# A change to a kernel

A Trainium2 kernel in raw Bass. Each change is traced through the code before it is run; then its result is given, and at the end why.

## The inputs

From the reference program:

~~~python
kernel_name = 'mk_gps_d2_gnn_r8_0c73e1'
~~~

The reference program's inputs, by name, type and shape:

~~~text
x: float32 [6250, 256]
src: int32 [200000]
dst: int32 [200000]
L0_gnn_W: float32 [256, 64]
L0_gnn_b: float32 [64]
L0_gnn_a_src: float32 [4, 64]
L0_gnn_a_dst: float32 [4, 64]
L0_mix_w_qkv: float32 [768, 256, 5]
L0_mix_bn_gamma: float32 [768]
L0_mix_bn_beta: float32 [768]
L0_mix_w_dw: float32 [768, 1, 5]
L0_mix_w_pw: float32 [768, 32, 1]
L0_mix_w_res: float32 [256, 512, 1]
L0_mix_b_res: float32 [256]
L0_ffn_Wg: float32 [256, 8]
L0_ffn_bg: float32 [8]
L0_ffn_bias: float32 [8]
L0_ffn_W1: float32 [8, 256, 512]
L0_ffn_b1: float32 [8, 512]
L0_ffn_W2: float32 [8, 512, 256]
L0_ffn_b2: float32 [8, 256]
L1_gnn_W: float32 [256, 256]
L1_gnn_attn_fc: float32 [4, 128]
L1_gnn_ln_gamma: float32 [256]
L1_gnn_ln_beta: float32 [256]
L1_gnn_ffn_w: float32 [256, 256]
L1_gnn_ffn_b: float32 [256]
L1_mix_Wqkv: float32 [256, 768]
L1_mix_Wproj: float32 [256, 256]
L1_mix_bproj: float32 [256]
L1_mix_ln_g: float32 [256]
L1_mix_ln_b: float32 [256]
L1_mix_Wg1: float32 [256, 64]
L1_mix_bg1: float32 [64]
L1_mix_Wg2: float32 [64, 256]
L1_mix_bg2: float32 [256]
L1_ffn_Wr: float32 [256, 8]
L1_ffn_br: float32 [8]
L1_ffn_W1: float32 [8, 256, 256]
L1_ffn_b1: float32 [8, 256]
L1_ffn_g1: float32 [8, 256]
L1_ffn_be1: float32 [8, 256]
L1_ffn_m1: float32 [8, 256]
L1_ffn_v1: float32 [8, 256]
L1_ffn_W2: float32 [8, 256, 256]
L1_ffn_b2: float32 [8, 256]
L1_ffn_g2: float32 [8, 256]
L1_ffn_be2: float32 [8, 256]
L1_ffn_m2: float32 [8, 256]
L1_ffn_v2: float32 [8, 256]
L1_ffn_Wo: float32 [8, 256, 256]
L1_ffn_bo: float32 [8, 256]
~~~

## The kernel

This version passes the check below. Parts that the changes do not touch are left out, as marked.

~~~python
import math
import numpy as np
import concourse.bass as bass
from concourse import mybir
from contextlib import ExitStack, contextmanager
F32 = mybir.dt.float32
BF16 = mybir.dt.bfloat16
I32 = mybir.dt.int32
U32 = mybir.dt.uint32
ALU = mybir.AluOpType
ACT = mybir.ActivationFunctionType
AX = mybir.AxisListType
ds = bass.ds
P = 128
N = 6250
NT = -(-N // P)
LAST = N - (NT - 1) * P
# ... lines 18 to 21 left out
KT = 8
STEP_RING = 4
# ... lines 24 to 27 left out
D = 256
NTP = NT + NT % 2
NPAD = NTP * P
HALF2 = NTP // 2
# ... lines 32 to 40 left out
    def __init__(self, eng, sem, per=0, turn=None):
        self.eng, self.sem, self.n, self.per, self.turn = eng, sem, 0, per, turn
# ... lines 43 to 68 left out
def stage_constants(nc, g, ctx):
    def sb(name, shape, dt=F32):
        return ctx.enter_context(nc.sbuf_tensor(name, shape, dt))
# ... lines 72 to 74 left out
    g.before = sb("before", [P, P])
# ... lines 76 to 79 left out
    with stage(nc) as own:
        made = own.enter_context(semaphore(nc, "iotas_made"))
        chain = own.enter_context(semaphore(nc, "const_chain"))
        with nc.Block() as block:
            @block.gpsimd
            def _(pool):
                nc.gpsimd.iota(g.iota_row[:, :], pattern=[[1, P]], base=0, channel_multiplier=0,
                               allow_small_or_imprecise_dtypes=True).then_inc(made, 1)
                nc.gpsimd.iota(g.lane[:, :], pattern=[[0, 1]], base=0, channel_multiplier=1,
                               allow_small_or_imprecise_dtypes=True).then_inc(made, 1)
                nc.gpsimd.memset(g.ones[:, :], 1.0).then_inc(made, 1)
            @block.vector
            def _(dve):
                dve.wait_ge(made, 3)
                nc.vector.tensor_scalar(g.ident[:, :], g.iota_row[:, :], g.lane[:, :], None, ALU.is_equal)
                nc.vector.tensor_scalar(g.ident_h[:, :], g.iota_row[:, :], g.lane[:, :], None, ALU.is_equal)
                nc.vector.memset(g.never[:, :], -BIG)
                nc.vector.tensor_scalar(g.before[:, :], g.iota_row[:, :], g.lane[:, :], None, ALU.is_gt)
# ... lines 98 to 104 left out
def stage_sort(nc, g, x, src, dst, ctx, slots_in):
    def sbp(name, shape, dt=F32):
        return ctx.enter_context(nc.sbuf_tensor(name, shape, dt))
# ... lines 108 to 127 left out
    with stage(nc) as own:
        def sb(name, shape, dt=F32):
            return own.enter_context(nc.sbuf_tensor(name, shape, dt))
        def sem(name):
            return own.enter_context(semaphore(nc, name))
# ... lines 133 to 148 left out
        padded = sb("padded", [P, NT, 2], I32)
        pad_key = sb("pad_key", [P, NT, 2], I32)
# ... lines 151 to 153 left out
        ps = own.enter_context(nc.psum_tensor("ps_keys", [P, 4, 512], F32))
# ... lines 155 to 157 left out
        ps_t = own.enter_context(nc.psum_tensor("ps_ends", [P, 512], F32))
        ps_b = own.enter_context(nc.psum_tensor("ps_pairs", [P, 2, 512], F32))
        cleared, loaded, iotas, counted = sem("last_cleared"), sem("edges_loaded"), sem("sort_iotas"), sem("blocks_counted")
# ... lines 161 to 166 stand in the diff
        turned = [sem("low_turned"), sem("high_turned")]
        kept = [sem("low_kept"), sem("high_kept")]
        at = [0, 0]
# ... lines 170 to 172 left out
        with nc.Block() as block:
            @block.sync
            def _(sp):
                sp.wait_ge(cleared, 2)
                sp.dma_start(srcs[:, 0:EC], src[0:EC * P].rearrange("(p j) -> p j", p=P)).then_inc(loaded, 16)
                sp.dma_start(dsts[:, 0:EC], dst[0:EC * P].rearrange("(p j) -> p j", p=P)).then_inc(loaded, 16)
                sp.dma_start(srcs[0:ER, EC:EJ], src[EC * P:E].rearrange("(p j) -> p j", j=1)).then_inc(loaded, 16)
                sp.dma_start(dsts[0:ER, EC:EJ], dst[EC * P:E].rearrange("(p j) -> p j", j=1)).then_inc(loaded, 16)
# ... lines 181 to 190 stand in the diff
                    sp.dma_start(g.row_list.rearrange("i (k n) -> (i k) n", n=P)[g0 * P:g1 * P, :].rearrange("(q p) n -> p q n", p=P),
                                 rows_t[:, g0:g1, :]).then_inc(list_out, 16)
                sp.wait_ge(list_out, 16 * len(LISTS))
            @block.gpsimd
            def _(pool):
                nc.gpsimd.iota(edge_of[:, :], pattern=[[-P, NT]], base=1 - P, channel_multiplier=0,
                               allow_small_or_imprecise_dtypes=True).then_inc(iotas, 1)
                nc.gpsimd.iota(lane_i[:, :], pattern=[[0, 1]], base=0, channel_multiplier=1).then_inc(iotas, 1)
                nc.gpsimd.iota(pad_no[:, :, :], pattern=[[0, NT], [P, 2]], base=0, channel_multiplier=1,
                               allow_small_or_imprecise_dtypes=True).then_inc(iotas, 1)
                nc.gpsimd.iota(padded[:, :, :], pattern=[[1, NT], [0, 2]], base=0, channel_multiplier=0).then_inc(iotas, 1)
# ... lines 202 to 207 stand in the diff
                act.wait_ge(loaded, 64)
                act.wait_ge(signed, 1)
                for b in range(NT):
# ... lines 211 to 215 left out
                for n, (what, k, _) in enumerate(steps):
                    for h in range(2):
                        to = keys[now[h]]
                        for c, (g0, g1) in enumerate(CHUNKS[h]):
                            lo, hi = g0 * P, g1 * P
                            act.wait_ge(turned[h], 2 * n + c + 1)
                            of = ps[:, 2 * h + c, 0:hi - lo]
# ... lines 223 to 268 left out
            def _(dve):
# ... lines 270 to 273 left out
                def exchange(of, to, lo, hi, bit):
                    step, n = 1 << bit, hi - lo
                    whole = n // (2 * step) * (2 * step)
# ... lines 277 to 316 left out
                def finish(h):
                    phase[h] += 1
                    dve.sem_inc(done[h], 1)
                def ready(h):
# ... lines 321 to 329 left out
                nc.vector.memset(dsts[:, EC:EJ], NPAD - 1).then_inc(cleared, 1)
# ... lines 331 to 364 left out
                for k in range(8, TOP + 1):
                    if k == TOP:
                        ready(0)
                        ready(1)
                        of, to = keys[now[0]], keys[1 - now[0]]
# ... lines 370 to 385 left out
                of, other = keys[now[0]][:, :].bitcast(I32), keys[1 - now[0]][:, :].bitcast(I32)
# ... lines 387 to 397 left out
def stage_aggregate(nc, g, tag, table, width, shared, rows, row_list, acc, top, guest):
    STEPS = TILES // KT
    TURNS = STEPS // STEP_RING
# ... lines 401 to 405 left out
    with stage(nc) as own:
        def sb(name, shape, dt=F32):
            return own.enter_context(nc.sbuf_tensor(name + tag, shape, dt))
        def sem(name):
            return own.enter_context(semaphore(nc, name + tag))
        got = sb("got", [P, STEP_RING, KT, width])
# ... lines 412 to 433 left out
        summed, added, chain, cleared = sem("summed"), sem("added"), sem("z_chain"), sem("acc_cleared")
# ... lines 435 to 437 left out
        block = own.enter_context(nc.Block())
# ... lines 439 to 446 left out
        def all_turns(eng, one_turn):
# ... lines 448 to 475 left out
        def _(sp):
            def load(turn, r, first):
                i = turn * STEP_RING + r
                if not (first and r < SPREAD_RING):
                    sp.wait_ge(hot_t_ready, i - (SPREAD_RING - 1))
                sp.dma_start(spread[:, r % SPREAD_RING, :], row_list[ds(i, 1), :].to_broadcast([P, KT * P])).then_inc(spread_in[r % SPREAD_RING], 16)
            def one_turn(turn, first, last):
                for r in range(STEP_RING):
                    load(turn, r, first)
                    guest.load(sp, turn, r)
            all_turns(sp, one_turn)
# ... lines 487 to 547 left out
        def _(dve):
# ... lines 549 to 625 left out
            def score_parts():
                link = Chain(dve, parted)
                of = rows[:, :].rearrange("p (t c) -> p t c", c=8)
# ... lines 629 to 651 left out
def stage_lower(nc, g, tag, acc):
    with stage(nc) as own:
        low = own.enter_context(nc.sbuf_tensor("low" + tag, [P, NT, 4], F32))
        chain = own.enter_context(semaphore(nc, "lower_chain" + tag))
        with nc.Block() as block:
            @block.vector
            def _(dve):
                link = Chain(dve, chain)
                sums = acc[:, :].rearrange("p (t w) -> p t w", w=AW)[:, 0:NT, 256:AW]
                bounds = g.rows[:, :].rearrange("p (t c) -> p t c", c=8)[:, 0:NT, 4:8]
                link(nc.vector.tensor_scalar(low[:, :, :], sums, LEAST, LOWER, ALU.is_lt, ALU.mult))
                nc.vector.tensor_tensor(bounds, bounds, low[:, :, :], ALU.subtract)
def aggregate_passes(nc, g, tag, table, width, shared, acc, top, guest):
    _, passes = nc.values_load_multi_w_load_instructions(g.passes[0:1, 0:1], min_val=1, max_val=MOST_PASSES)
# ... lines 666 to 670 left out
def stage_ln_stats(nc, g, tag, eps=1e-5, source=None):
# ... lines 672 to 675 left out
    with stage(nc) as own:
        def sem(name):
            return own.enter_context(semaphore(nc, name + tag))
        stats = own.enter_context(nc.sbuf_tensor("stats" + tag, [P, NTP * 6], F32))
        sd = own.enter_context(nc.sbuf_tensor("sd" + tag, [P, NTP], F32))
        got, spread, chain, rooted = sem("stat_got"), sem("spread"), sem("stat_chain"), sem("rooted")
# ... lines 682 to 701 left out
            def _(act):
                act.wait_ge(spread, 1)
                nc.scalar.activation(sd[:, :], sd[:, :], ACT.Sqrt).then_inc(rooted, 1)
def stage_l0_gnn_table(nc, g, w, w_t, b, a_src, a_dst, table):
    with stage(nc) as own:
        def sb(name, shape, dt=F32):
            return own.enter_context(nc.sbuf_tensor(name, shape, dt))
        def sem(name):
            return own.enter_context(semaphore(nc, name))
# ... lines 711 to 717 left out
        bias = sb("bias_bc", [P, 72])
# ... lines 719 to 727 left out
        row = sb("row0", [P, NTP, 72])
# ... lines 729 to 733 left out
        loaded, chain, prepared, biased = sem("w0_loaded"), sem("f0_chain"), sem("w0_prepared"), sem("b0_ready")
# ... lines 735 to 780 left out
            def _(pool):
                pool.wait_ge(maxes, 1)
                nc.gpsimd.partition_all_reduce(allmax[:, :], colmax[:, :], P, bass.bass_isa.ReduceOp.max).then_inc(reduced, 1)
# ... lines 784 to 889 left out
        def sb(name, shape, dt=F32):
            return own.enter_context(nc.sbuf_tensor(name, shape, dt))
        def sem(name):
            return own.enter_context(semaphore(nc, name))
# ... lines 894 to 899 left out
        loaded, made, seen, chain, root = sem("wq_loaded"), sem("bn_h"), sem("bn_seen"), sem("bn_chain"), sem("bn_root")
        laid, bd0 = sem("mix_laid"), sem("bd_zero")
        own.enter_context(nc.allow_non_contiguous_dma(reason="per channel columns"))
# ... lines 903 to 920 left out
            def _(pool):
                nc.gpsimd.memset(bd[:, :, :], 0.0).then_inc(bd0, 1)
# ... lines 923 to 938 left out
            def _(act):
                act.wait_ge(root, 1)
                nc.scalar.activation(tmp[:, :], tmp[:, :], ACT.Sqrt).then_inc(root, 1)
# ... lines 942 to 962 left out
class BallMix:
# ... lines 964 to 969 left out
    def enter(self, own):
        nc = self.nc
        def sb(name, shape, dt=F32):
            return own.enter_context(nc.sbuf_tensor(name, shape, dt))
        def sem(name):
            return own.enter_context(semaphore(nc, name))
        self.xin = sb("mix_xin", [P, 2, P])
# ... lines 977 to 991 left out
        self.banks = own.enter_context(nc.psum_tensor("ps_mix", [P, 3, 512], F32))
# ... lines 993 to 1005 left out
    def load(self, sp, turn, r):
        if r == 0 and self.has(turn):
            if self.later_than(turn, 1):
                sp.wait_ge(self.h_made, turn * 2)
            sp.dma_start(self.xin[:, :, :], self.mix.f_t[ds(turn, 1), :, :, :].rearrange("o p c n -> (o p) c n")).then_inc(self.x_in, 16)
    def tensor(self, pe, turn, r):
        nc, A, B, C = self.nc, self.banks[:, 0, :], self.banks[:, 1, :], self.banks[:, 2, :]
# ... lines 1013 to 1151 left out
def stage_l0_join(nc, g, x, mix, acc):
# ... lines 1153 to 1155 left out
    with stage(nc) as own:
        def sem(name):
            return own.enter_context(semaphore(nc, name))
        def sb(name, shape):
            return own.enter_context(nc.sbuf_tensor(name, shape, F32))
# ... lines 1161 to 1166 left out
        ft_ready, sq, edge, back, told = sem("ft_ready"), sem("ft_sq"), sem("x_edge"), sem("x_back"), sem("x_told")
        with nc.Block() as block:
            @block.sync
            def _(sp):
                half = NT // 2
                sp.dma_start(x2[:, 0:half, :], x[0:half * P, :].rearrange("(t p) d -> p t d", p=P)).then_inc(back, 16)
                sp.dma_start(x2[:, half:NT - 1, :], x[half * P:(NT - 1) * P, :].rearrange("(t p) d -> p t d", p=P)).then_inc(back, 16)
                sp.wait_ge(edge, 1)
                sp.dma_start(x2[0:LAST, NT - 1, :], x[(NT - 1) * P:N, :]).then_inc(back, 16)
# ... lines 1176 to 1218 left out
SUP = 7
SW = SUP * P
HW = SW // 2
SUPS = NT // SUP
EXPERTS = 8
assert SUPS * SUP == NT and HW <= 512
def stage_turn(nc, g, tag, fill, width, out=None, table=None, source=None, keep_xt=True, gate=None):
# ... lines 1226 to 1229 left out
    with stage(nc) as own:
        def sb(name, shape, dt=F32):
            return own.enter_context(nc.sbuf_tensor(name + tag, shape, dt))
        def sem(name):
            return own.enter_context(semaphore(nc, name + tag))
# ... lines 1235 to 1237 left out
        bias = sb("bias_bc", [P, width])
        fill(own, wl, bias)
        xs = sb("xs", [P, 2, D])
        st = sb("st", [P, 2, 2, P])
        row = sb("row", [P, 2, width])
# ... lines 1243 to 1249 left out
        with nc.Block() as block:
            if table is not None:
                @block.sync
                def _(sp):
                    def put(turn, r):
# ... lines 1255 to 1321 left out
            def _(dve):
# ... lines 1323 to 1328 left out
                def finish(turn, r, first):
                    i = turn * 2 + r
                    dve.wait_ge(rowed, i + 1)
                    if table is None and out is None:
                        nc.vector.tensor_tensor(row[:, r, :], ps_r[:, r, 0:width], bias[:, :], ALU.add).then_inc(row_ready, 1)
                        dve.wait_ge(row_ready, i + 1)
                        xr = g.x[:, ds(i, 1), :].rearrange("p t d -> p (t d)")
# ... lines 1336 to 1375 left out
def load_wide(nc, own, tag, pairs, biases=(), bias=None):
    loaded = own.enter_context(semaphore(nc, "wide_loaded" + tag))
    chain = own.enter_context(semaphore(nc, "wide_chain" + tag))
    parts = [own.enter_context(nc.sbuf_tensor(f"wide_part{k}" + tag, [P, b.shape[0]], F32)) for k, b in enumerate(biases)]
    with nc.allow_non_contiguous_dma(reason="columns of weights"), nc.Block() as block:
        @block.sync
        def _(sp):
            for to, of in pairs:
                sp.dma_start(to, of).then_inc(loaded, 16)
            for to, of in zip(parts, biases):
                sp.dma_start(to[:, :], of.rearrange("(o n) -> o n", o=1).to_broadcast([P, of.shape[0]])).then_inc(loaded, 16)
            sp.wait_ge(loaded, 16 * (len(pairs) + len(parts)))
# ... lines 1388 to 1398 left out
def stage_softmax8(nc, g, comb):
    with stage(nc) as own:
        m = own.enter_context(nc.sbuf_tensor("m_soft", [P, NTP], F32))
        chain = own.enter_context(semaphore(nc, "soft_chain"))
# ... lines 1403 to 1416 left out
            def _(act):
                act.wait_ge(dif, 1)
                nc.scalar.activation(lg, lg, ACT.Exp).then_inc(exped, 1)
class ExpertBias:
    def __init__(self, nc, g, own, tag, comb, b_out):
        self.nc, self.g, self.comb, self.b_out = nc, g, comb, b_out
# ... lines 1423 to 1427 left out
        self.zeroed, self.loaded, self.turned, self.staged, self.made, self.added = (
            own.enter_context(semaphore(nc, n + tag)) for n in ("bo_zero", "bo_in", "c_turned", "c_staged", "cb_made", "cb_added"))
    def load(self, sp):
        sp.wait_ge(self.zeroed, 1)
        for q in range(4):
            for v in range(4):
                at = 32 * q + 8 * v
                sp.dma_start(self.bo[at:at + 8, v, :], self.b_out).then_inc(self.loaded, 16)
        sp.wait_ge(self.loaded, 256)
# ... lines 1437 to 1442 left out
    def make(self, pe):
        nc = self.nc
        for k in range(self.groups):
            n = min(P, NTP * 8 - k * P)
            nc.tensor.transpose(self.ps_t[0:n, k * P:(k + 1) * P], self.comb[:, k * P:k * P + n], self.g.ident[:, :]).then_inc(self.turned, 1)
        pe.wait_ge(self.staged, 2)
        pe.wait_ge(self.loaded, 256)
        for j in range(HALF2):
            if j >= 2:
                pe.wait_ge(self.added, j - 1)
# ... lines 1453 to 1462 left out
    def add(self, dve, j, bank):
        dve.wait_ge(self.made, j + 1)
        two = self.g.x[:, ds(2 * j, 2), :]
        self.nc.vector.tensor_tensor(two, two, self.ps_b[:, bank, :].rearrange("p (t d) -> p t d", t=2), ALU.add).then_inc(self.added, 1)
def stage_expert_bias(nc, g, tag, comb, b_out):
    with stage(nc) as own:
        bias = ExpertBias(nc, g, own, tag, comb, b_out)
        with nc.Block() as block:
            @block.sync
            def _(sp):
                bias.load(sp)
            @block.scalar
            def _(act):
                bias.keep(act)
            @block.tensor
            def _(pe):
                bias.make(pe)
            @block.vector
            def _(dve):
                bias.clear()
                for j in range(HALF2):
                    bias.add(dve, j, j % 2)
SLOT_TILES = -(-((2 * N + EXPERTS * (P - 1)) // P) // 4) * 4
WIDE_E = 512
def stage_route(nc, g, comb):
    with stage(nc) as own:
        def sb(name, shape, dt=F32):
            return own.enter_context(nc.sbuf_tensor(name, shape, dt))
        def sem(name):
            return own.enter_context(semaphore(nc, name))
# ... lines 1493 to 1496 left out
        at = sb("at8", [P, NTP])
# ... lines 1498 to 1504 left out
        base = sb("base8", [P, 8])
# ... lines 1506 to 1516 left out
        with nc.Block() as block:
            @block.gpsimd
            def _(pool):
                nc.gpsimd.iota(tile_no[:, :], pattern=[[1, SLOT_TILES]], base=0, channel_multiplier=0,
                               allow_small_or_imprecise_dtypes=True).then_inc(iotas, 1)
            @block.scalar
            def _(act):
                act.wait_ge(dif, 1)
                nc.scalar.activation(m[1], m[1], ACT.Exp).then_inc(exped, 1)
            @block.tensor
            def _(pe):
# ... lines 1528 to 1533 left out
                nc.tensor.matmul(ps_b[:, 0:SLOT_TILES], g.ones[0:8, :], past[:, :], start=True, stop=True).then_inc(tiles_of, 1)
            @block.vector
            def _(dve):
                link = Chain(dve, chain)
                link(nc.vector.tensor_scalar(back8[:, :], g.iota_row[:, 0:8], -1.0, 8.0, ALU.mult, ALU.add))
                for k in range(2):
                    link(nc.vector.tensor_reduce(m[k], lg, AX.X, ALU.max))
                    link(nc.vector.tensor_tensor(eq[:, :, :], lg, wide(m[k]), ALU.is_equal))
                    back = back8[:, :].unsqueeze(1).to_broadcast([P, NTP, 8])
# ... lines 1543 to 1547 left out
                nc.vector.tensor_tensor(m[1], m[1], m[0], ALU.subtract).then_inc(dif, 1)
# ... lines 1549 to 1555 left out
                dve.sem_inc(counted, 1)
# ... lines 1557 to 1561 left out
                dve.sem_inc(ends, 1)
# ... lines 1563 to 1576 left out
                nc.vector.tensor_scalar(g.tile_expert[:, :], ps_b[0:1, 0:SLOT_TILES], float(EXPERTS - 1), None, ALU.min)
# ... lines 1578 to 1584 left out
def stage_send(nc, g, w1, b1, w2, slots_in):
    RING = 4
    TURNS = (NT - 1) // RING
    assert TURNS * RING == NT - 1
# ... lines 1589 to 1595 stand in the diff
        with nc.Block() as block:
            @block.sync
            def _(sp):
                for e in range(EXPERTS):
                    sp.dma_start(g.w1s[:, e * 2:e * 2 + 2, :], w1[e].rearrange("(c p) n -> p c n", p=P)).then_inc(weights, 16)
                    sp.dma_start(g.w2s[:, e * 4:e * 4 + 4, :], w2[e].rearrange("(c p) n -> p c n", p=P)).then_inc(weights, 16)
                    sp.dma_start(g.b1s[:, e, :], b1[e:e + 1, :].to_broadcast([P, WIDE_E])).then_inc(weights, 16)
                sp.wait_ge(weights, 16 * 3 * EXPERTS)
                for r in range(RING):
                    sp.wait_ge(sent[r], 32 * TURNS + (32 if r == 0 else 0))
            @block.vector
            def _(dve):
                def row(turn, r, first):
                    t = turn * RING + r
# ... lines 1610 to 1617 stand in the diff
                    for r in range(RING):
                        row(turn, r, False)
# ... lines 1620 to 1636 stand in the diff
    with stage(nc) as own:
        def sb(name, shape, dt=F32):
            return own.enter_context(nc.sbuf_tensor(name, shape, dt))
        def sem(name):
# ... lines 1641 to 1653 stand in the diff
        def later(turn, r, by):
            return turn + (r + by) // RING, (r + by) % RING
        def all_turns(eng, steps):
            def one(turn, first, last):
# ... lines 1658 to 1665 left out
            one(0, True, False)
            with eng.Fori(1, TURNS - 1) as turn:
                one(turn, False, False)
            one(TURNS - 1, False, True)
# ... lines 1670 to 1673 left out
        with nc.Block() as block:
            @block.sync
            def _(sp):
                def load(turn, r, new, first):
# ... lines 1678 to 1692 stand in the diff
            def _(pe):
                def turn_x(turn, r, new, first):
                    j = turn * RING + r
                    pe.wait_ge(loaded[r], turn * 16 + 16)
                    if not new:
                        pe.wait_ge(x_kept, j - 1)
                    for c in range(2):
                        last = nc.tensor.transpose(ps_x[:, r % 2, c * P:(c + 1) * P], xin[:, r, c * P:(c + 1) * P], g.ident[:, :])
                    last.then_inc(x_turned, 1)
                def widen(turn, r, new, first):
# ... lines 1703 to 1705 left out
                    if not new:
# ... lines 1707 to 1748 left out
            def _(dve):
                def bias(turn, r, new, first):
# ... lines 1751 to 1753 left out
                    if not new:
# ... lines 1755 to 1757 left out
                def keep_y(turn, r, new, first):
                    j = turn * RING + r
                    dve.wait_ge(y_made, j + 1)
                    if not first:
# ... lines 1762 to 1830 stand in the diff
            return own.enter_context(nc.sbuf_tensor(name, shape, dt))
        def sem(name):
            return own.enter_context(semaphore(nc, name))
# ... lines 1834 to 1842 left out
        zero, loaded, made, biased, wide = sem("a1_zero"), sem("l1_loaded"), sem("a1_made"), sem("b1_made"), sem("bet_spread")
        with nc.allow_non_contiguous_dma(reason="columns of weights"), nc.Block() as block:
            @block.sync
            def _(sp):
# ... lines 1847 to 1851 left out
                sp.dma_start(bg[:, :], bg1.rearrange("(o n) -> o n", o=1).to_broadcast([P, 64])).then_inc(loaded, 16)
                sp.wait_ge(zero, 1)
                for h in range(4):
                    at = 64 * (h % 2)
                    sp.dma_start(a[at:at + 64, h // 2, h:h + 1], attn[h:h + 1, 64:128].rearrange("o d -> d o")).then_inc(loaded, 16)
                    sp.dma_start(a[at:at + 64, h // 2, 4 + h:5 + h], attn[h:h + 1, 0:64].rearrange("o d -> d o")).then_inc(loaded, 16)
# ... lines 1858 to 1870 left out
            def _(dve):
# ... lines 1872 to 1874 left out
                for c in range(2):
                    nc.vector.tensor_copy(bet_w[:, c, :], bet[:, c:c + 1].to_broadcast([P, P])).then_inc(wide, 1)
# ... lines 1877 to 1882 left out
def fill_folded(nc, gamma, beta, w, b):
    def fill(own, wl, bias):
        def sb(name, shape, dt=F32):
            return own.enter_context(nc.sbuf_tensor(name, shape, dt))
        def sem(name):
            return own.enter_context(semaphore(nc, name))
# ... lines 1889 to 1894 left out
        loaded, biased, wide = sem("f_loaded"), sem("f_biased"), sem("f_spread")
        with nc.allow_non_contiguous_dma(reason="columns of weights"), nc.Block() as block:
            @block.sync
            def _(sp):
                sp.dma_start(raw[:, :, :], w.rearrange("(c p) n -> p c n", p=P)).then_inc(loaded, 16)
                sp.dma_start(gam[:, :], gamma.rearrange("(c p) -> p c", p=P)).then_inc(loaded, 16)
                sp.dma_start(bet[:, :], beta.rearrange("(c p) -> p c", p=P)).then_inc(loaded, 16)
                sp.dma_start(bb[:, :], b.rearrange("(o n) -> o n", o=1).to_broadcast([P, D])).then_inc(loaded, 16)
                sp.wait_ge(loaded, 64)
            @block.tensor
            def _(pe):
                pe.wait_ge(loaded, 64)
                pe.wait_ge(wide, 2)
                for c in range(2):
                    last = nc.tensor.matmul(psb[:, 0:D], bet_w[:, c, :], raw[:, c, :], start=(c == 0), stop=(c == 1))
                last.then_inc(biased, 1)
            @block.vector
            def _(dve):
                dve.wait_ge(loaded, 64)
                for c in range(2):
                    nc.vector.tensor_copy(bet_w[:, c, :], bet[:, c:c + 1].to_broadcast([P, P])).then_inc(wide, 1)
                    nc.vector.tensor_scalar(wl[:, c, :], raw[:, c, :], gam[:, c:c + 1], None, ALU.mult)
                dve.wait_ge(biased, 1)
                nc.vector.tensor_tensor(bias[:, :], psb[:, 0:D], bb[:, :], ALU.add)
    return fill
def stage_second_norm(nc, g, rstd2):
    with stage(nc) as own:
        chain, rooted = own.enter_context(semaphore(nc, "n2_chain")), own.enter_context(semaphore(nc, "n2_root"))
        with nc.Block() as block:
            @block.vector
            def _(dve):
                link = Chain(dve, chain)
                link(nc.vector.tensor_tensor(rstd2[:, :], g.rstd[:, :], g.rstd[:, :], ALU.mult))
                link(nc.vector.tensor_tensor(rstd2[:, :], rstd2[:, :], g.var[:, :], ALU.mult))
                link(nc.vector.tensor_scalar(rstd2[:, :], rstd2[:, :], 1e-5, None, ALU.add))
                dve.wait_ge(rooted, 1)
                link(nc.vector.reciprocal(rstd2[:, :], rstd2[:, :]))
            @block.scalar
            def _(act):
                act.wait_ge(chain, 3)
                nc.scalar.activation(rstd2[:, :], rstd2[:, :], ACT.Sqrt).then_inc(rooted, 1)
def stage_l1_peaks(nc, g, mix, hg, w_qkv, wq_t, b_proj):
# ... lines 1937 to 1940 left out
    with stage(nc) as own:
        def sb(name, shape, dt=F32):
            return own.enter_context(nc.sbuf_tensor(name, shape, dt))
        def sem(name):
            return own.enter_context(semaphore(nc, name))
# ... lines 1946 to 1951 left out
        loaded, made, seen, wide, spread = sem("mix_loaded"), sem("k_made"), sem("k_seen"), sem("k_wide"), sem("k_spread")
        chain, gelued, biased, kept, masked, lowered = sem("k_chain"), sem("gelued"), sem("x_biased"), sem("mix_kept"), sem("masked"), sem("k_lowered")
        with nc.allow_non_contiguous_dma(reason="row of bias"), nc.Block() as block:
            @block.sync
            def _(sp):
                sp.dma_start(wkv[:, :, :], w_qkv[:, D:3 * D].rearrange("(c p) n -> p c n", p=P)).then_inc(loaded, 16)
                sp.dma_start(wqt[:, :, :], wq_t.rearrange("(c p) n -> p c n", p=P)).then_inc(loaded, 16)
                sp.dma_start(bp[:, :], b_proj.rearrange("(o n) -> o n", o=1).to_broadcast([P, D])).then_inc(loaded, 16)
# ... lines 1960 to 1970 left out
            def _(act):
                nc.scalar.activation(hg[:, :], hg[:, :], ACT.Gelu).then_inc(gelued, 1)
# ... lines 1973 to 1992 left out
            def _(dve):
# ... lines 1994 to 2002 left out
                nc.vector.tensor_tensor(g.x[:, :, :], g.x[:, :, :], bp[:, :].unsqueeze(1).to_broadcast([P, NTP, D]), ALU.add).then_inc(biased, 1)
# ... lines 2004 to 2012 left out
class GateMix:
# ... lines 2014 to 2019 left out
    def enter(self, own):
        nc = self.nc
        def sb(name, shape, dt=F32):
            return own.enter_context(nc.sbuf_tensor(name, shape, dt))
        def sem(name):
            return own.enter_context(semaphore(nc, name))
        self.xin = sb("gate_xin", [P, 2, 2, P])
# ... lines 2027 to 2036 left out
        self.banks = own.enter_context(nc.psum_tensor("ps_gate_mix", [P, 4, 512], F32))
        self.x_in, self.kv_made, self.kv_kept, self.used = sem("gm_x_in"), sem("gm_kv_made"), sem("gm_kv_kept"), sem("gm_used")
# ... lines 2039 to 2052 left out
    def out_tile(self, turn, r, behind=0):
# ... lines 2054 to 2061 left out
    def load(self, sp, turn, r):
# ... lines 2063 to 2207 left out
def stage_l1_messages(nc, g, acc, top, table):
    with stage(nc) as own:
        def sb(name, shape, dt=F32):
            return own.enter_context(nc.sbuf_tensor(name, shape, dt))
        def sem(name):
            return own.enter_context(semaphore(nc, name))
# ... lines 2214 to 2221 left out
        with nc.Block() as block:
            @block.sync
            def _(sp):
                for s in range(SUPS):
                    if s >= 2:
                        sp.wait_ge(wh_used, s - 1)
                    sp.dma_start(wh[:, s % 2, :, :], table[s * SW:(s + 1) * SW, 0:D].rearrange("(t p) d -> p t d", p=P)).then_inc(wh_in[s % 2], 16)
            @block.gpsimd
            def _(pool):
                pool.wait_ge(peak, 1)
                nc.gpsimd.partition_all_reduce(ga[:, :], gm[:, :], P, bass.bass_isa.ReduceOp.max).then_inc(reduced, 1)
            @block.scalar
            def _(act):
                act.wait_ge(low, 1)
                nc.scalar.activation(ex[:, :, :], ex[:, :, :], ACT.Exp).then_inc(exped, 1)
# ... lines 2237 to 2254 left out
def stage_ffn(nc, g, comb, w1, w2, wo, bn1, bn2):
    EPS = 0.001
    with stage(nc) as own:
        def sb(name, shape, dt=F32):
            return own.enter_context(nc.sbuf_tensor(name, shape, dt))
        def sem(name):
            return own.enter_context(semaphore(nc, name))
# ... lines 2262 to 2272 left out
        p_in, root, ready, chain = sem("bn_in"), sem("bnf_root"), sem("bnf_ready"), sem("bnf_chain")
        h_made, h_ready, y_made, y_used, o_own = sem("hf_made"), sem("hf_ready"), sem("yf_made"), sem("yf_used"), sem("own_ready")
        with nc.Block() as block:
            @block.sync
            def _(sp):
# ... lines 2278 to 2282 left out
                def load(pair, par):
                    for k in range(3):
                        for c in range(2):
                            sp.dma_start(ws[:, par, k, c, :], views[k][ds((pair * 2 + par) * 2 + c, 1), :, :].rearrange("o p n -> (o p) n"))\
                              .then_inc(w_in[par], 16)
# ... lines 2288 to 2294 left out
            def _(pe):
# ... lines 2296 to 2306 left out
                def step(pair, par, s, ahead):
# ... lines 2308 to 2312 left out
                    for k in range(SUP):
                        pe.wait_ge(y_used, q * SUP + (k + 1))
# ... lines 2315 to 2336 left out
            def _(act):
                act.wait_ge(chain, 1)
                nc.scalar.activation(scale[:, :, :], scale[:, :, :], ACT.Sqrt).then_inc(root, 1)
                act.sem_inc(h_ready, 4)
                act.wait_ge(ready, 2)
                def step(pair, par, s, first):
                    q = (pair * 2 + par) * SUPS + s
                    for l, h in enumerate((h1, h2)):
                        if l == 1 and not first:
                            act.wait_ge(y_made, q * SUP)
# ... lines 2347 to 2372 left out
            def _(dve):
# ... lines 2374 to 2379 left out
                dve.sem_inc(ready, 1)
                link(nc.vector.tensor_tensor(shift[:, :, :], par_in[:, :, 0, :], par_in[:, :, 3, :], ALU.subtract))
                link(nc.vector.tensor_tensor(shift[:, :, :], shift[:, :, :], scale[:, :, :], ALU.mult))
                nc.vector.tensor_tensor(shift[:, :, :], shift[:, :, :], par_in[:, :, 2, :], ALU.add).then_inc(ready, 1)
                dve.sem_inc(y_used, 3)
                def step(pair, par, s):
                    q = (pair * 2 + par) * SUPS + s
                    for k in range(SUP):
                        dve.wait_ge(y_made, q * SUP + (k + 1))
                        dve.wait_ge(y_used, q * SUP + (k + 2))
                        t = s * SUP + k
                        xr = g.x[:, ds(t, 1), :].rearrange("p t d -> p (t d)")
                        nc.vector.scalar_tensor_tensor(xr, ps_y[:, k % 4, 0:D], comb[:, ds(t * 8 + pair * 2 + par, 1)], xr,
                                                       ALU.mult, ALU.add).then_inc(y_used, 1)
                with dve.Fori(0, EXPERTS // 2) as pair:
                    for par in range(2):
                        with dve.Fori(0, SUPS) as s:
                            step(pair, par, s)
def build_all(nc, A, out):
    table0 = nc.dram_tensor("table0", [NPAD, 68], F32).ap()
    ball_rows = nc.dram_tensor("ball_rows", [NTP, P, 2, P], F32).ap()
# ... lines 2401 to 2408 stand in the diff
        g.row_list = nc.dram_tensor("row_list", [TILES // KT, KT * P], BF16).ap()
        stage_constants(nc, g, ctx)
        g.rows = ctx.enter_context(nc.sbuf_tensor("rows", [P, NTP * 8], F32))
        g.top = ctx.enter_context(nc.sbuf_tensor("top", [P, KT, 4], F32))
        g.x = ctx.enter_context(nc.sbuf_tensor("x_res", [P, NTP, D], F32))
        g.mean = ctx.enter_context(nc.sbuf_tensor("ln_mean", [P, NTP], F32))
        g.rstd = ctx.enter_context(nc.sbuf_tensor("ln_rstd", [P, NTP], F32))
        g.var = ctx.enter_context(nc.sbuf_tensor("ln_var", [P, NTP], F32))
        stage_sort(nc, g, A["x"], A["src"], A["dst"], ctx, slots_in)
        with ExitStack() as mid:
# ... lines 2419 to 2430 left out
            with ExitStack() as own:
                acc = own.enter_context(nc.sbuf_tensor("acc0", [P, NTP * AW], F32))
                aggregate_passes(nc, g, "_0", table0, 68, True, acc, g.top, BallMix(nc, g, mix))
                stage_l0_join(nc, g, A["x"], mix, acc)
        with ExitStack() as own:
# ... lines 2436 to 2438 left out
            g.share = own.enter_context(nc.sbuf_tensor("share", [P, 2, NTP], F32))
            g.slot = own.enter_context(nc.sbuf_tensor("slot", [P, 2, NTP], U32))
            g.tile_expert = own.enter_context(nc.sbuf_tensor("tile_expert", [1, SLOT_TILES], I32))
            comb = own.enter_context(nc.sbuf_tensor("comb0", [P, NTP * 8], F32))
            stage_ln_stats(nc, g, "_1")
            def fill(own, wl, bias):
                load_wide(nc, own, "_1", [(wl[:, :, :], A["L0_ffn_Wg"].rearrange("(c p) n -> p c n", p=P))],
                          [A["L0_ffn_bg"], A["L0_ffn_bias"]], bias)
# ... lines 2447 to 2454 stand in the diff
            mix = Space()
            mix.f_t, mix.x_t, mix.h_t = ball_rows, x_rows, hidden_rows
            mix.w_qkv, mix.wq_t, mix.k_low = A["L1_mix_Wqkv"], A["L1_mix_Wq_t"], k_low
            mix.w_proj, mix.wg2, mix.bg2 = A["L1_mix_Wproj"], A["L1_mix_Wg2"], A["L1_mix_bg2"]
            mix.wkv, mix.wqt, mix.small, mix.mask = sbm("wkv", [P, 2, 512]), sbm("wqt", [P, 2, D]), sbm("wg2", [65, D]), sbm("head_mask", [P, P])
            with ExitStack() as own:
                g.xt = own.enter_context(nc.sbuf_tensor("xt2", [P, 2, NPAD], F32))
# ... lines 2462 to 2465 left out
                stage_turn(nc, g, "_2", fill_l1(nc, A["L1_gnn_W"], A["L1_gnn_W_t"], A["L1_gnn_attn_fc"], A["L1_mix_ln_g"], A["L1_mix_ln_b"],
                                                A["L1_mix_Wg1"], A["L1_mix_bg1"]), 328, table=table1, gate=(hg, rstd2))
                stage_l1_peaks(nc, g, mix, hg, A["L1_mix_Wqkv"], A["L1_mix_Wq_t"], A["L1_mix_bproj"])
# ... lines 2469 to 2477 left out
        with ExitStack() as own:
            g.xt = own.enter_context(nc.sbuf_tensor("xt3", [P, 2, NPAD], F32))
            comb = own.enter_context(nc.sbuf_tensor("comb1", [P, NTP * 8], F32))
# ... lines 2481 to 2490 left out
        with nc.Block() as block:
            @block.sync
            def _(sp):
                sp.dma_start(out[0:(NT - 1) * P, :].rearrange("(t p) d -> p t d", p=P), g.x[:, 0:NT - 1, :]).then_inc(saved, 16)
                sp.dma_start(out[(NT - 1) * P:N, :], g.x[0:LAST, NT - 1, :]).then_inc(saved, 16)
                sp.wait_ge(saved, 32)
# ... lines 2497 to 2522 left out
~~~

## The check

Each version is built for the chip and then run in the instruction-level simulator with its race detector on. The run must end, and the outputs must be finite and agree with the reference within bounds. A version can fail by a data race, a semaphore race, a deadlock, NaN or inf, wrong values, a read of memory that it has not written, or a refusal by the build. The simulator fills memory that was never written with NaN and refuses most reads of bytes that still belong to an earlier tile.

## Change 1, to the kernel above

~~~diff
--- before.py
+++ after.py
@@ -161,6 +161,7 @@
         sums, ends, ends_t, past_ready, blocks_of = sem("count_sums"), sem("ends_made"), sem("ends_turned"), sem("past_ready"), sem("pair_blocks")
         chain, signed = sem("sort_chain"), sem("lane_signed")
         nought = sb("nought", [P, D])
+        blank_row = sb("blank_row", [P, SLOT_TILES], I32)
         nought_made, slots_clear = sem("nought_made"), sem("slots_clear")
         x_blank, x_loaded = sem("x_blank"), sem("x_loaded")
         done = [sem("low_phase_done"), sem("high_phase_done")]
@@ -181,10 +182,12 @@
                 sp.dma_start(g.x[:, 0:NT - 1, :], x[0:(NT - 1) * P, :].rearrange("(t p) d -> p t d", p=P)).then_inc(x_loaded, 16)
                 sp.wait_ge(x_blank, 1)
                 sp.dma_start(g.x[0:LAST, NT - 1, :], x[(NT - 1) * P:N, :]).then_inc(x_loaded, 16)
-                sp.wait_ge(nought_made, 1)
-                sp.dma_start(slots_in.rearrange("(t p) d -> p t d", p=P),
-                             nought[:, :].unsqueeze(1).to_broadcast([P, slots_in.shape[0] // P, D])).then_inc(slots_clear, 16)
-                sp.wait_ge(slots_clear, 16)
+                sp.wait_ge(nought_made, 2)
+                slot_rows = slots_in.rearrange("(t p) d -> p t d", p=P)
+                sp.dma_start(slot_rows[:, :, 0:D], nought[:, :].unsqueeze(1).to_broadcast([P, SLOT_TILES, D])).then_inc(slots_clear, 16)
+                with nc.allow_non_contiguous_dma(reason="one word of each row"):
+                    sp.dma_start(slot_rows[:, :, D:D + 1].bitcast(I32), blank_row[:, :].unsqueeze(2)).then_inc(slots_clear, 16)
+                sp.wait_ge(slots_clear, 32)
                 sp.wait_ge(x_loaded, 32)
                 for c, (g0, g1) in enumerate(LISTS):
                     sp.wait_ge(list_kept, c + 1)
@@ -202,6 +205,7 @@
                 nc.gpsimd.iota(pair_no[:, :], pattern=[[1, PAIRS]], base=0, channel_multiplier=0,
                                allow_small_or_imprecise_dtypes=True).then_inc(iotas, 1)
                 nc.gpsimd.memset(nought[:, :], 0.0).then_inc(nought_made, 1)
+                nc.gpsimd.iota(blank_row[:, :], pattern=[[P, SLOT_TILES]], base=2 * NPAD, channel_multiplier=1).then_inc(nought_made, 1)
                 nc.gpsimd.memset(g.x[:, NT - 1:NTP, :], 0.0).then_inc(x_blank, 1)
             @block.scalar
             def _(act):
@@ -1589,7 +1593,9 @@
     with stage(nc) as own:
         def sem(name):
             return own.enter_context(semaphore(nc, name))
-        xn = own.enter_context(nc.sbuf_tensor("xn_send", [P, RING, D], F32))
+        xn = own.enter_context(nc.sbuf_tensor("xn_send", [P, RING, 2, D + 1], F32))
+        home = own.enter_context(nc.sbuf_tensor("home_row", [P, NTP, 2], I32))
+        homes = sem("homes_made")
         st = own.enter_context(nc.sbuf_tensor("slot_send", [P, RING, 2], U32))
         ready, weights = sem("row_to_send"), sem("expert_weights_in")
         sent = [sem(f"row_sent{r}") for r in range(RING)]
@@ -1610,8 +1616,11 @@
                     if not first:
                         dve.wait_ge(sent[r], turn * 32)
                     nc.vector.tensor_copy(st[:, r, :].unsqueeze(2), g.slot[:, :, ds(t, 1)]).then_inc(ready, 1)
-                    nc.vector.tensor_scalar(xn[:, r, :], g.x[:, ds(t, 1), :].rearrange("p t d -> p (t d)"),
-                                            g.mean[:, ds(t, 1)], g.rstd[:, ds(t, 1)], ALU.subtract, ALU.mult).then_inc(ready, 1)
+                    nc.vector.tensor_copy(xn[:, r, :, D:D + 1].bitcast(I32), home[:, ds(t, 1), :].rearrange("p t k -> p k t")).then_inc(ready, 1)
+                    for k in range(2):
+                        nc.vector.tensor_scalar(xn[:, r, k, 0:D], g.x[:, ds(t, 1), :].rearrange("p t d -> p (t d)"),
+                                                g.mean[:, ds(t, 1)], g.rstd[:, ds(t, 1)], ALU.subtract, ALU.mult).then_inc(ready, 1)
+                dve.wait_ge(homes, 1)
                 for r in range(RING):
                     row(0, r, True)
                 with dve.Fori(1, TURNS) as turn:
@@ -1620,17 +1629,18 @@
                 row(TURNS, 0, False)
             @block.gpsimd
             def _(pool):
+                nc.gpsimd.iota(home[:, :, :], pattern=[[P, NTP], [NPAD, 2]], base=0, channel_multiplier=1).then_inc(homes, 1)
                 def send(turn, r, lanes):
-                    pool.wait_ge(ready, turn * (2 * RING) + (2 * r + 2))
+                    pool.wait_ge(ready, turn * (4 * RING) + (4 * r + 4))
                     pool.nop(nofuse=True)
                     for k in range(2):
                         pool.indirect_dma_start(slots_in, bass.IndirectOffsetOnAxis(ap=st[0:lanes, r, k:k + 1], axis=0),
-                                                xn[0:lanes, r, :], None).then_inc(sent[r], 16)
+                                                xn[0:lanes, r, k, :], None).then_inc(sent[r], 16)
                 with pool.Fori(0, TURNS) as turn:
                     for r in range(RING):
                         send(turn, r, P)
                 send(TURNS, 0, LAST)
-def stage_experts(nc, g, slots_in, slots_out):
+def stage_experts(nc, g, slots_in, y_rows):
     RING = 4
     TURNS = SLOT_TILES // RING
     PE_, DVE_ = mybir.EngineType.PE, mybir.EngineType.DVE
@@ -1641,13 +1651,15 @@
             return own.enter_context(semaphore(nc, name))
         def pb(name):
             return own.enter_context(nc.psum_tensor(name, [P, 2, 512], F32))
-        xin = sb("xin_e", [P, RING, D])
+        xin = sb("xin_e", [P, RING, D + 1])
+        home = sb("home_e", [P, RING, 1], U32)
         xt = sb("xt_e", [P, 2, 2, P])
         h = sb("h_e", [P, 2, WIDE_E])
         ht = sb("ht_e", [P, 2, 4, P])
         y = sb("y_e", [P, RING, D])
         ps_x, ps_h, ps_ht, ps_y = pb("ps_xe"), pb("ps_he"), pb("ps_hte"), pb("ps_ye")
         loaded = [sem(f"x_in{r}") for r in range(RING)]
+        home_kept = sem("home_kept_e")
         out = [sem(f"y_out{r}") for r in range(RING)]
         x_turned, x_kept, h_made, h_ready = sem("x_turned_e"), sem("x_kept_e"), sem("h_made_e"), sem("h_ready_e")
         h_turned, ht_ready, y_made, y_kept = sem("h_turned_e"), sem("ht_ready_e"), sem("y_made_e"), sem("y_kept_e")
@@ -1678,15 +1690,24 @@
                     j = turn * RING + r
                     if not first:
                         sp.wait_ge(x_turned, j - (RING - 1))
+                        sp.wait_ge(home_kept, j - (RING - 1))
                     sp.dma_start(xin[:, r, :], slots_in[ds(j * P, P), :]).then_inc(loaded[r], 16)
                 all_turns(sp, [(0, load)])
             @block.gpsimd
             def _(pool):
+                def keep_home(turn, r, new, first):
+                    pool.wait_ge(loaded[r], turn * 16 + 16)
+                    if not first:
+                        pool.wait_ge(out[r], turn * 16)
+                    nc.gpsimd.tensor_copy(home[:, r, :], xin[:, r, D:D + 1].bitcast(U32)).then_inc(home_kept, 1)
                 def put(turn, r, new, first):
                     j = turn * RING + r
+                    pool.wait_ge(home_kept, j + 1)
                     pool.wait_ge(y_kept, j + 1)
-                    pool.dma_start(slots_out[ds(j * P, P), :], y[:, r, :]).then_inc(out[r], 16)
-                all_turns(pool, [(0, put)])
+                    pool.nop(nofuse=True)
+                    pool.indirect_dma_start(y_rows, bass.IndirectOffsetOnAxis(ap=home[:, r, :], axis=0),
+                                            y[:, r, :], None).then_inc(out[r], 16)
+                all_turns(pool, [(2, keep_home), (0, put)])
                 for r in range(RING):
                     pool.wait_ge(out[r], 16 * TURNS)
             @block.tensor
@@ -1762,69 +1783,55 @@
                         dve.wait_ge(out[r], turn * 16)
                     nc.vector.tensor_copy(y[:, r, :], ps_y[:, r % 2, 0:D]).then_inc(y_kept, 1)
                 all_turns(dve, [(2, bias), (0, keep_y)])
-def stage_collect(nc, g, comb, b2, slots_out):
-    RING = 4
-    TURNS = (NT - 1) // RING
+def stage_collect(nc, g, comb, b2, y_rows):
     with stage(nc) as own:
         def sem(name):
             return own.enter_context(semaphore(nc, name))
-        got = own.enter_context(nc.sbuf_tensor("got_y", [P, RING, 2, D], F32))
-        st = own.enter_context(nc.sbuf_tensor("slot_back", [P, RING, 2], U32))
+        got = own.enter_context(nc.sbuf_tensor("got_y", [P, 2, 2, SUP, D], F32))
         bias = ExpertBias(nc, g, own, "_1", comb, b2)
-        ready, added = sem("slots_ready"), sem("y_added")
-        back = [sem(f"y_back{r}") for r in range(RING)]
+        added, used = sem("y_added"), sem("y_used")
+        back = [sem("y_back0"), sem("y_back1")]
         with nc.Block() as block:
             @block.sync
             def _(sp):
+                def load(s):
+                    if s >= 2:
+                        sp.wait_ge(used, s - 1)
+                    for k in range(2):
+                        sp.dma_start(got[:, s % 2, k, :, :], y_rows[k * NPAD + s * SW:k * NPAD + (s + 1) * SW, :].rearrange("(t p) d -> p t d", p=P))\
+                            .then_inc(back[s % 2], 16)
+                load(0)
+                load(1)
                 bias.load(sp)
+                for s in range(2, SUPS):
+                    load(s)
             @block.scalar
             def _(act):
                 bias.keep(act)
             @block.tensor
             def _(pe):
                 bias.make(pe)
-            @block.gpsimd
-            def _(pool):
-                def fetch(turn, r, lanes):
-                    pool.wait_ge(ready, turn * RING + (r + 1))
-                    pool.nop(nofuse=True)
-                    for k in range(2):
-                        pool.indirect_dma_start(got[0:lanes, r, k, :], None, slots_out,
-                                                bass.IndirectOffsetOnAxis(ap=st[0:lanes, r, k:k + 1], axis=0)).then_inc(back[r], 16)
-                with pool.Fori(0, TURNS) as turn:
-                    for r in range(RING):
-                        fetch(turn, r, P)
-                fetch(TURNS, 0, LAST)
             @block.vector
             def _(dve):
-                def slots(turn, r):
-                    nc.vector.tensor_copy(st[:, r, :].unsqueeze(2), g.slot[:, :, ds(turn * RING + r, 1)]).then_inc(ready, 1)
-                def add(turn, r, lanes):
-                    t = turn * RING + r
-                    dve.wait_ge(back[r], turn * 32 + 32)
-                    xr = g.x[0:lanes, ds(t, 1), :].rearrange("p t d -> p (t d)")
+                def add(t):
+                    s, lanes = t // SUP, LAST if t == NT - 1 else P
                     for k in range(2):
-                        nc.vector.scalar_tensor_tensor(xr, got[0:lanes, r, k, :], g.share[0:lanes, k, ds(t, 1)], xr,
-                                                       ALU.mult, ALU.add).then_inc(added, 1)
-                        dve.wait_ge(added, t * 2 + (k + 1))
+                        if k == 1 or t >= 1:
+                            dve.wait_ge(added, 2 * t + k)
+                        last = nc.vector.scalar_tensor_tensor(g.x[0:lanes, t, :], got[0:lanes, s % 2, k, t % SUP, :], g.share[0:lanes, k, t:t + 1],
+                                                              g.x[0:lanes, t, :], ALU.mult, ALU.add)
+                        last.then_inc(added, 1)
                 bias.clear()
-                for r in range(RING):
-                    slots(0, r)
-                with dve.Fori(0, TURNS - 1) as turn:
-                    for r in range(RING):
-                        add(turn, r, P)
-                        slots(turn + 1, r)
-                        if r % 2:
-                            bias.add(dve, turn * (RING // 2) + r // 2, r // 2)
-                            dve.wait_ge(bias.added, turn * (RING // 2) + (r // 2 + 1))
-                for r in range(RING):
-                    add(TURNS - 1, r, P)
-                    if r == 0:
-                        slots(TURNS, 0)
-                    if r % 2:
-                        bias.add(dve, (TURNS - 1) * (RING // 2) + r // 2, r // 2)
-                add(TURNS, 0, LAST)
-                bias.add(dve, HALF2 - 1, 0)
+                for t in range(NT):
+                    if t % SUP == 0:
+                        dve.wait_ge(back[t // SUP % 2], 32 * (t // SUP // 2 + 1))
+                    add(t)
+                    if t % SUP == SUP - 1:
+                        dve.wait_ge(added, 2 * t + 2)
+                        dve.sem_inc(used, 1)
+                for j in range(HALF2):
+                    dve.wait_ge(added, min(4 * j + 4, 2 * NT))
+                    bias.add(dve, j, j % 2)
 def fill_l1(nc, w, w_t, attn, gamma, beta, wg1, bg1):
     def fill(own, wl, bias):
         def sb(name, shape, dt=F32):
@@ -2401,8 +2408,8 @@
     x_rows = nc.dram_tensor("x_rows", [NTP, P, D], F32).ap()
     k_low = nc.dram_tensor("k_low", [1, D], F32).ap()
     hidden_rows = nc.dram_tensor("hidden_rows", [NTP, P, 64], F32).ap()
-    slots_in = nc.dram_tensor("slots_in", [SLOT_TILES * P, D], F32).ap()
-    slots_out = nc.dram_tensor("slots_out", [SLOT_TILES * P, D], F32).ap()
+    slots_in = nc.dram_tensor("slots_in", [SLOT_TILES * P, D + 1], F32).ap()
+    y_rows = nc.dram_tensor("y_rows", [2 * NPAD + SLOT_TILES * P, D], F32).ap()
     table1 = nc.dram_tensor("table1", [NPAD, AW], F32).ap()
     with ExitStack() as ctx:
         g = Space()
@@ -2447,8 +2454,8 @@
             stage_turn(nc, g, "_1", fill, 8, out=comb, keep_xt=False)
             stage_route(nc, g, comb)
             stage_send(nc, g, A["L0_ffn_W1"], A["L0_ffn_b1"], A["L0_ffn_W2"], slots_in)
-            stage_experts(nc, g, slots_in, slots_out)
-            stage_collect(nc, g, comb, A["L0_ffn_b2"], slots_out)
+            stage_experts(nc, g, slots_in, y_rows)
+            stage_collect(nc, g, comb, A["L0_ffn_b2"], y_rows)
         with ExitStack() as mid:
             def sbm(name, shape):
                 return mid.enter_context(nc.sbuf_tensor(name, shape, F32))
~~~

### Trace

1. The diff, hunk by hunk.
- Sort: adds `blank_row` [P, SLOT_TILES] I32. The clear of `slots_in` splits into a D-column DMA and a one-word DMA; `nought_made` waits for 2, `slots_clear` for 32.
- Send: `xn` becomes [P, 4, 2, 257]. Adds `home` [P, 50, 2] and semaphore `homes`; `ready` counts 4 per row.
- Experts: `xin` gains a column. Adds `home` [P, 4, 1] and `home_kept`; the plain write of `slots_out` becomes a scatter into `y_rows`.
- Collect: the indirect fetches go. Plain loads fill `got` [P, 2, 2, 7, 256], with semaphores `back`, `used`, `added`.
- build_all: `slots_in` is 257 wide, `y_rows` has 2*NPAD + SLOT_TILES*P rows, and the calls follow.

2. Constants. N = 6250 gives NT = 49, LAST = 106, NTP = 50, NPAD = 6400. SLOT_TILES: 12500 + 1016 = 13516, /128 gives 105, rounded up to a multiple of 4: 108. `y_rows` has 12800 + 13824 = 26624 rows. SW = 896, SUPS = 7.

3. Is every word of `slots_in` set before a read? `slot_rows[:, :, 0:D]` takes zeros and column 256 takes `blank_row` = 12800 + 128t + p, up to 26623, the last row of `y_rows`. The two increments of `nought_made` are the memset and the iota, so 2 means both are complete. Sync then waits for 32 from two DMAs. The word DMA has 13824 elements, 864 per engine over 16, far below the 65,535 that the Trainium skill's DMA page gives as the limit per engine. Closed.

4. Send counts. One row gives 1 (slots) + 1 (home) + 2 (rows) = 4. Turn 0, r = 0 waits for 4; turn 5, r = 2 waits for 80 + 12 = 92, and its row is number 22, 23*4 = 92. The last, `send(TURNS, 0, LAST)`, waits for 192 + 4 = 196 = 49*4. Reuse of `xn[:, r]` and `st[:, r]` is held by `dve.wait_ge(sent[r], turn * 32)`, two DMAs of 16. `home` is made by Pool and read after `dve.wait_ge(homes, 1)`. Its value is 128t + 6400k + p, and both copy operands are [P, 2, 1] I32. Integers below 2^24 survive the Vector engine's fp32 path. Read as fp32 they are finite subnormals, and the DMA copies F32 to F32 without a cast.

5. Do the scatters name a row twice? Real slots carry t*128 + p < 6250, or that plus 6400; untouched slots carry distinct rows from 12800 up. No index repeats in one DMA or between two.

6. Experts, ring reuse. `load` j waits for `x_turned` and `home_kept` at j - 3, which is the end of both reads of tile j - 4 in that slot. `put` j waits for `home_kept` j + 1 and `y_kept` j + 1, then reads `home[:, r, :]`. `keep_home` of turn 1, r = 0 must wait for `out[0]` >= 16, under `if not first`. Whether `first` follows the shifted turn rests on `one`, whose body is left out; no fault can be charged to it. The Pool copy touches only SBUF and is U32 to U32, so it is legal there.

7. Can experts block? With two ahead, Pool reaches `keep_home` 4 just before `put` 2, and it needs `out[0]` from `put` 0, already issued. `keep_home` 4 needs `load` 4, which needs `home_kept` >= 1 and `x_turned` >= 1. Middle trip j = 50: `keep_home` 52 needs `put` 48, issued two places earlier. The end has Pool wait for 16*27 on each `out`. The cycle suspicion closes on these orders.

8. Collect counts. `load(0)`, `load(1)` run at once; `load(2)` waits for `used` >= 1, posted after `added` >= 14. At t = 14 Vector waits for `back[0]` >= 64, and at t = 42 (s = 6) for 32*4 = 128; loads 0, 2, 4, 6 give exactly 128. Each add waits for `added` at 2t + k, so the chain on `g.x[:, t]` is ordered. The bias loop waits for min(4j + 4, 98), and the last total is 98. Tensor needs `bias.added` >= j - 1, supplied by earlier iterations. Sync's stop in `bias.load` depends only on `bias.clear()`, Vector's first work. The removed fetches take `ready` and `slot_back` with them, and nothing printed still uses either.

9. Space in collect: `got` grows from 8192 to 28672 bytes per partition. The full total depends on left-out allocations, while the visible large items, `x_res` at 51200 and about 81920 of expert weights if held in F32, leave considerable room below about 208 KiB.

10. Who writes the bytes that the new loads read? For s = 6, k = 0 the slice is rows 5376 to 6271; for k = 1 it is 11776 to 12671. Real home rows end at 6249 and 12649, since `send(TURNS, 0, LAST)` passes only 106 lanes, and the blank rows start at 12800. Rows 6250 to 6271 and 12650 to 12671 therefore have no writer: no memset, no plain DMA, and `y_rows` is a new tensor named only by experts and collect. The old `slots_out` was fully written by `slots_out[ds(j * P, P), :]` for all 108 tiles, and the old fetch used live lanes.

11. Does a later limit close this? `add(48)` uses `lanes = LAST`, so lanes 106 to 127 of `got` never reach `g.x` and the sums stay right. That guards the compute but not the DMA, whose source still spans all 128 partitions at t % SUP = 6. The load moves 22 NaN-filled rows per k on every schedule. The check names a read of memory that the version has not written as a failure; whether a plain copy is held to that is the remaining doubt.

12. Weighing: slot, home and semaphore arithmetic hold, and no race or cycle was found in printed lines. The one certain irregularity is the final pair of loads in collect, which read never-written rows of `y_rows`. The forecast is a refusal there as an unwritten read, with a substantial chance that the copy is tolerated because its values go unused.

Verdict before the run: it reads memory that it has not written, or goes out of bounds (chance of passing: 47 in 100).

### Result

The version produced NaN or inf.

~~~text
NonfiniteError: y_rows has 5632 nan elements, 2.455357142857143%
~~~

## Trying a fix

Step 10 names the fault: the rows 6250 to 6271 of `y_rows` without a writer. They are 22 x 256 = 5632 elements of the 896 x 256 in one load of s = 6, the message's 2.455 percent. Rows 12650 to 12671 repeat it for k = 1.

~~~diff
--- before.py
+++ after.py
@@ -1799,6 +1799,11 @@
                         sp.wait_ge(used, s - 1)
                     for k in range(2):
-                        sp.dma_start(got[:, s % 2, k, :, :], y_rows[k * NPAD + s * SW:k * NPAD + (s + 1) * SW, :].rearrange("(t p) d -> p t d", p=P))\
+                        full = SUP - 1 if s == SUPS - 1 else SUP
+                        lo = k * NPAD + s * SW
+                        hi = lo + full * P
+                        sp.dma_start(got[:, s % 2, k, 0:full, :], y_rows[lo:hi, :].rearrange("(t p) d -> p t d", p=P))\
                             .then_inc(back[s % 2], 16)
+                        if full < SUP:
+                            sp.dma_start(got[0:LAST, s % 2, k, full, :], y_rows[hi:hi + LAST, :]).then_inc(back[s % 2], 16)
                 load(0)
                 load(1)
@@ -1825,5 +1830,5 @@
                 for t in range(NT):
                     if t % SUP == 0:
-                        dve.wait_ge(back[t // SUP % 2], 32 * (t // SUP // 2 + 1))
+                        dve.wait_ge(back[t // SUP % 2], 32 * (t // SUP // 2 + 1) + (32 if t // SUP == SUPS - 1 else 0))
                     add(t)
                     if t % SUP == SUP - 1:
~~~

For s = 6 each k now loads six full tiles and then 106 lanes of tile 48, ending at rows 6249 and 12649, which the scatters write. `add(48)` reads only those lanes. The new count is `back[0]`: loads 0, 2 and 4 give 96 and load 6 gives 64, so the last wait is 160. No space is added. Wrong values behind the new routing remain possible, as the run stopped before comparing outputs. Chance of passing: 88 in 100.

The patched version passed the check.

The pass bears out that the shorter loads close the fault, with the count of 160 kept in step with them; the patched version was not run on a chip. The patch cures it, since rows without a writer are no longer read. The change stays whole, at the price of one more DMA per k in the last block. Writing the spare rows of `y_rows` before collect would have served as well.

## Why change 1 failed

The deciding rule comes from the check and the message: memory that was never written holds NaN in the simulator, and a DMA whose source holds NaN is refused there, even if the values go unused.

Before the change two things protected these lines. The plain write of `slots_out` covered all 108 tiles, and the last indirect fetch took only `LAST` lanes.

A chip would not be harmed by this fault. `add` stops at `lanes = LAST`, so lanes 106 to 127 never reach `g.x`; only the checker objects.

The trace in hindsight. The cause was reached; the manner of failure was not. Step 10 decided it.

Step 12 is false where it says "a refusal there as an unwritten read": the run reported `NonfiniteError` on `y_rows`.

The result settles the doubt of steps 11 and 12 about a copy whose values go unused: it is not tolerated. Step 6 rested on the left-out body of `one`, and step 9 on a partial space sum; the patched version passed with both places untouched. No second fault showed.

To carry over. When indexed fetches limited to live lanes are replaced by whole-block loads, compare each block's row range, the last one's above all, with the rows that the scatter or any other writer really writes. A later compute slice limits what is used, not what the DMA reads.
